# A change to a kernel

A Trainium2 kernel in raw Bass. Each change is traced through the code before it is run; then its result is given, and at the end why.

## The inputs

From the reference program:

~~~python
kernel_name = 'mk_lm_tower_d1_tok_ids256_r4_1c4cf9'
~~~

The reference program's inputs, by name, type and shape:

~~~text
x: int32 [8, 256]
L0_tok_byte_embed: float32 [64, 32]
L0_tok_channel_embed: float32 [4, 32]
L0_tok_start_token: float32 [32]
L0_tok_in_w: float32 [64, 32]
L0_tok_in_b: float32 [64]
L0_tok_conv_w: float32 [6, 64, 64, 3]
L0_tok_conv_b: float32 [6, 64]
L0_tok_pw_w: float32 [6, 64, 64]
L0_tok_pw_b: float32 [6, 64]
L0_tok_out1_w: float32 [64, 64]
L0_tok_out1_b: float32 [64]
L0_tok_out2_w: float32 [64, 64]
L0_tok_out2_b: float32 [64]
L0_attn_Q: float32 [8, 64, 64]
L0_attn_E: float32 [8, 64, 64]
L0_ffn_ln1_w: float32 [64]
L0_ffn_ln2_w: float32 [64]
L0_ffn_wq: float32 [64, 64]
L0_ffn_wk: float32 [32, 64]
L0_ffn_wv: float32 [32, 64]
L0_ffn_wo: float32 [64, 64]
L0_ffn_router_w: float32 [8, 64]
L0_ffn_w1: float32 [8, 170, 64]
L0_ffn_w2: float32 [8, 64, 170]
L0_ffn_w3: float32 [8, 170, 64]
~~~

## The kernel

This version passes the check below. Parts that the changes do not touch are left out, as marked.

~~~python
import concourse.bass as bass
from concourse import mybir
from contextlib import ExitStack
import numpy as np
B, T, C, V, EMB = 8, 256, 64, 64, 32
LAYERS, TAPS, PAD = 6, 3, 64
HEADS = 8
NH, NKV, HD = 4, 2, 16
NE, HID, MAIN = 8, 170, 128
REM = HID - MAIN
PAIRS, TILES, P = 4, 16, 128
RC = 3
# ... lines 13 to 18 left out
ATT_SCALE, FFN_SCALE, HH_SCALE = 64.0, 16.0, 4.0
def tower(nc, x, tcn_w, tcn_b, out2_b, emb, in_b, attn_q, attn_e, qkv_w, wo_t, ln1, ln2, router,
          w1m, w1r, w3m, w3r, w2m, w2r, cos_t, sin_t, out):
    f32, f16, bf16, i32 = mybir.dt.float32, mybir.dt.float16, mybir.dt.bfloat16, mybir.dt.int32
# ... lines 23 to 27 left out
    with ctx:
        def sb(name, shape, dt=f32):
            return ctx.enter_context(nc.sbuf_tensor(name, shape, dt))
        def sem(name):
            return ctx.enter_context(nc.semaphore(name))
        banks = ctx.enter_context(nc.psum_tensor("bank", [P, 8, 512], f32))
        bank = [banks[:, i, :] for i in range(8)]
# ... lines 35 to 57 left out
        ident16 = sb("ident16", [P, P], f16)
        identb = sb("identb", [P, P], bf16)
        trimul = sb("trimul", [P, 64])
# ... lines 61 to 64 left out
        L = sb("L", [P, TILES, V])
        h = sb("h", [P, TILES, V])
        cen = sb("cen", [P, 2, 4, V])
        sqr = sb("sqr", [P, 2, 4, V])
# ... lines 69 to 83 stand in the diff
        hh = shared[:, 0:RING * 512].rearrange("p (j c) -> p j c", j=RING)
        hhx = shared[:, RING * 512:RING * 512 + CH * 512].bitcast(f16) \
            .rearrange("p (j w c) -> p j w c", j=CH, w=2)
        qT = sb("qT", [P, 2, 4, 512])
        oT = sb("oT", [P, 2, 4, P])
        oTx = sb("oTx", [P, 2, 2, 4, P], f16)
        ewx = sb("ewx", [P, 2, 4, C], f16)
# ... lines 91 to 95 left out
        WOH = 2 * C + 2
# ... lines 97 to 102 left out
        rot = sb("rot", [P, 4, 96])
        qst = sb("qst", [P, 2, 4, 6, 6, HD], bf16)
# ... lines 105 to 142 left out
        names = ["ld_tok", "ld_emb", "ld_tcn0", "ld_tcn1", "ld_lns", "ld_attn", "ld_ffn", "ld_w1", "ld_w3", "ld_w2", "stored", "wlow_ready", "high_cast", "lns_ready",
                 "gchain", "consts", "memz", "bd_zero", "vchain", "embc_ready", "table_ps", "table_ready",
# ... lines 145 to 153 stand in the diff
                 "rexp_ready", "gate_ready", "a_ps", "b_ps", "sil_ready", "hh_ready", "w2_ps", "mix_ready",
# ... lines 155 to 161 stand in the diff
        GATE_STEPS = ((3, 4, 6), (14, 15, 16), (25, 26, 27), (30, 31, 34))
        ROUTE_BANK = ((1, 0), (1, 0), (2, 256), (2, 288))
        A_BANK, B_BANK, DOWN_BANK, SUM_BANK, LAST_BANK = (0, 4), (3, 5), (6, 1), 2, (0, 7)
# ... lines 165 to 171 left out
        def _(sp):
# ... lines 173 to 216 left out
            for n_ in range(NH):
                c0 = WOH * (n_ // 2) + C * (n_ % 2)
# ... lines 219 to 226 left out
        def _(pool):
            n = [0]
            def link(ins):
                n[0] += 1
                ins.then_inc(S["gchain"], 1)
                pool.wait_ge(S["gchain"], n[0])
            made = [0]
            def const(ins):
                made[0] += 1
                ins.then_inc(S["consts"], 1)
                pool.wait_ge(S["consts"], made[0])
# ... lines 238 to 266 left out
            link(nc.gpsimd.memset(trimul[:, :], 1.0))
            for half in range(2):
                q = slice(64 * half, 64 * half + 64)
                const(nc.gpsimd.affine_select(out=trimul[q, :], in_=trimul[q, :], compare_op=ALU.is_ge, fill=0.0, base=0,
# ... lines 271 to 279 stand in the diff
                const(nc.gpsimd.affine_select(out=m[:, :, :], in_=m[:, :, :], compare_op=ALU.is_ge, fill=NEG, base=0,
# ... lines 281 to 290 left out
            def split(dst, src, ready):
                link(nc.gpsimd.tensor_copy(dst[:, :, 0, :], src))
                nc.gpsimd.tensor_tensor(dst[:, :, 1, :], src, dst[:, :, 0, :], ALU.subtract).then_inc(S[ready], 1)
            def inverse_root(dst, src, p, before, ready):
                g4 = slice(4 * p, 4 * p + 4)
                pool.wait_ge(S[before], p + 1)
# ... lines 297 to 300 left out
            def first_split(p):
# ... lines 302 to 308 stand in the diff
                nc.gpsimd.tensor_tensor(h[:, g4, :], L[:, g4, :], stat[:, 1, g4].unsqueeze(2)
                                        .to_broadcast([P, 4, V]), ALU.subtract).then_inc(S["h_ready"], 1)
            def variance2_root(p):
                inverse_root(12, 11, p, "var2_ready", "rstd2_ready")
# ... lines 313 to 318 left out
            def square2_root(p):
                inverse_root(6, 5, p, "q1_ready", "rinv_ready")
            def second_split(p):
                pool.wait_ge(S["hr_ready"], p + 1)
                if p:
                    pool.wait_ge(S["trh_ps"], p)
                split(shlB[:, :, :, :], hrB[:, :, :], "hsplit_ready")
            def third_root(p):
                inverse_root(8, 7, p, "ss_ready", "r2_ready")
            def third_split(p):
# ... lines 329 to 335 stand in the diff
                link(nc.gpsimd.tensor_tensor(m[:, :, 0:2, :], m[:, :, 0:2, :], m[:, :, 2:4, :], ALU.add))
# ... lines 337 to 344 left out
            def low_part(u):
# ... lines 346 to 348 left out
                    pool.wait_ge(S["w2_ps"], 16 * (n_ - 1) + 4 * FREED[i] + 4)
# ... lines 350 to 370 stand in the diff
                qk = rq[:, :, 0:96]
# ... lines 372 to 378 left out
                nc.gpsimd.tensor_scalar(vaug[:, TILES - 4:TILES, :, 0:HD],
                                        rq[:, :, 96:128].rearrange("p a (n e) -> p a n e", e=HD), 1.0 / FFN_SCALE,
                                        None, ALU.mult).then_inc(S["v2_ready"], 1)
                pool.wait_ge(S["v2_ready"], 1)
            first_parts = [0]
            def pair_parts(p):
# ... lines 385 to 395 left out
                r6 = rope[:, :, :].rearrange("p a (n e) -> p a n e", e=HD)
                t6 = rot[:, :, :].rearrange("p a (n e) -> p a n e", e=HD)
                d_ = qst[:, p % 2, :, :, :, :]
                q_, k_ = slice(0, 4), slice(4, 6)
# ... lines 400 to 405 left out
            def pair_copies(p):
                d_ = qst[:, p % 2, :, :, :, :]
                q_, k_ = slice(0, 4), slice(4, 6)
# ... lines 409 to 413 left out
            def low_rows(g):
                pool.wait_ge(S["o_high"], g + 1)
                nc.gpsimd.tensor_tensor(oTx[:, g % 2, 1, :, :], oT[:, g % 2, :, :], oTx[:, g % 2, 0, :, :],
                                        ALU.subtract).then_inc(S["o_low"], 1)
                pool.wait_ge(S["o_low"], g + 1)
            for g in range(TILES):
                p, s = g // 4, g % 4
                if g:
# ... lines 422 to 440 stand in the diff
            pair_parts(2)
            second_split(3)
# ... lines 443 to 472 left out
        def _(act):
# ... lines 474 to 533 left out
            def exponentials(p):
                act.wait_ge(S["lsub_ready"], p + 1)
                if p >= 2:
# ... lines 537 to 590 stand in the diff
                    act.wait_ge(S["e_ps"], g - 1)
                nc.scalar.copy(oTx[:, g % 2, 0, :, :], oT[:, g % 2, :, :]).then_inc(S["o_high"], 1)
            def h_rows(p):
                act.wait_ge(S["trh_ps"], p + 1)
                nc.scalar.copy(hTs[:, 4 * p:4 * p + 4, :].rearrange("p a b -> p (a b)"),
                               bank[QKV_BANK[p]][:, 0:256].bitcast(f16)).then_inc(S["hTs_ready"], 1)
            def stacked(g):
# ... lines 598 to 603 stand in the diff
            q_out(0, 2)
            q_out(0, 3)
            outer_out(0)
            exponentials(0)
# ... lines 608 to 636 stand in the diff
                act.wait_ge(S["p2_ps"], 3 * b + u + 1)
# ... lines 638 to 641 left out
            def y_rows(b):
# ... lines 643 to 645 left out
                nc.scalar.copy(yT[:, b % 2, :], bank[7][:, 0:T]).then_inc(S["yT_ready"], 1)
# ... lines 647 to 658 left out
            def second_copies():
                d_ = qst[:, 1, :, :, :, :]
                q_, k_ = slice(0, 4), slice(4, 6)
# ... lines 662 to 718 left out
        def _(dve):
            n = [0]
            def link(ins):
                n[0] += 1
                ins.then_inc(S["vchain"], 1)
                dve.wait_ge(S["vchain"], n[0])
# ... lines 725 to 824 left out
            def ln0_b(p):
                centre(p, L[:, 4 * p:4 * p + 4, :], cen[:, p % 2], sqr[:, p % 2], 3, "var_ready")
# ... lines 827 to 830 left out
            def ln0_c(p):
                g4 = slice(4 * p, 4 * p + 4)
# ... lines 833 to 843 stand in the diff
            def mask_omega(g):
# ... lines 845 to 859 stand in the diff
                if p:
                    dve.wait_ge(S["hr_ready"], p)
                centre(p, h[:, 4 * p:4 * p + 4, :], cenB[:, :, :], sqrB[:, :, :], 11, "var2_ready")
            def last_centre():
                g4 = slice(TILES - 4, TILES)
                h_ = h[:, g4, :]
                dve.wait_ge(S["hr_ready"], 3)
# ... lines 867 to 886 left out
            def ln2_c(p):
                g4 = slice(4 * p, 4 * p + 4)
                dve.wait_ge(S["rstd2_ready"], p + 1)
                link(V_.tensor_tensor(xf[:, g4, :], cenB[:, :, :], bc4(stat[:, 12, g4]), ALU.mult))
                link(V_.tensor_tensor(stat[:, 10, g4], stat[:, 12, g4], stat[:, 12, g4], ALU.mult))
                link(V_.tensor_tensor(stat[:, 10, g4], stat[:, 10, g4], stat[:, 9, g4], ALU.mult))
                V_.tensor_scalar(stat[:, 5, g4], stat[:, 10, g4], 1.0 / V, 1e-6, ALU.mult, ALU.add) \
                    .then_inc(S["q1_ready"], 1)
            def ln2_d(p):
                g4 = slice(4 * p, 4 * p + 4)
                dve.wait_ge(S["rinv_ready"], p + 1)
                if p:
                    dve.wait_ge(S["hsplit_ready"], p)
                V_.tensor_tensor(hrB[:, :, :], xf[:, g4, :], bc4(stat[:, 6, g4]), ALU.mult) \
                    .then_inc(S["hr_ready"], 1)
            def rotary(p):
                dve.wait_ge(S["qkv_ps"], p + 1)
                if p == 2:
                    dve.wait_ge(S["parts1_ready"], 6)
                src = bank[QKV_BANK[p]][:, :].rearrange("p (a c) -> p a c", a=4)
                qk = src[:, :, 0:96]
                for d in range(2):
                    def half(ap, k):
# ... lines 910 to 943 stand in the diff
            last_residual(2)
            last_residual(3)
            logits_out(0)
            dve.wait_ge(S["logits_read"], 1)
            ln0_b(0)
            ln0_a(0)
# ... lines 950 to 957 stand in the diff
            ln0_a(1)
            ln0_b(1)
# ... lines 960 to 972 stand in the diff
                if g == 6:
# ... lines 974 to 1003 stand in the diff
                d_ = nms[:, b % 2, :, 0:3 * NH].rearrange("p a (n k) -> p a n k", k=3)
# ... lines 1005 to 1009 left out
                V_.tensor_tensor(d_[:, :, :, 2], r_, d_[:, :, :, 1], ALU.subtract).then_inc(S["nms_ready"], 1)
# ... lines 1011 to 1016 left out
            def shares(b):
# ... lines 1018 to 1020 left out
                for half, b_ in enumerate((2, 7)):
                    heads = slice(2 * half, 2 * half + 2)
# ... lines 1023 to 1209 left out
        def _(pe):
            def mm(out_, l_, r_, a, z, skip=False):
                return nc.tensor.matmul(out_, l_, r_, start=a, stop=z, skip_group_check=skip)
# ... lines 1213 to 1289 left out
            def prep(p):
                pe.wait_ge(S["s_ready"], p + 1)
                pe.wait_ge(S["consts"], 3)
# ... lines 1293 to 1299 stand in the diff
                                            s2[:, p % 2, a, :, :].rearrange("p a b -> p (a b)"), identf[:, :])
                r.then_inc(S["tr32_ps"], 1)
# ... lines 1302 to 1383 stand in the diff
                    r = nc.tensor.transpose(b_[:, 64 * a:64 * a + 64].bitcast(f16),
                                            shlB[:, a, :, :].rearrange("p a b -> p (a b)"), ident16[:, :])
                r.then_inc(S["trh_ps"], 1)
            def qkv(p):
                pe.wait_ge(S["hTs_ready"], p + 1)
# ... lines 1389 to 1394 left out
                r.then_inc(S["qkv_ps"], 1)
            def stack(g):
                p = g // 4
                if p >= 2:
                    pe.wait_ge(S["parts2_ready"], 6 * (p - 1))
                elif p == 1:
# ... lines 1401 to 1409 stand in the diff
                    pe.wait_ge(S["rq_ready"], 1)
                for n_ in range(6):
                    r = nc.tensor.transpose(bank[stack_bank(g)][0:96, 64 * n_:64 * n_ + 64].bitcast(bf16),
                                            qst[:, p % 2, g % 4, n_, :, :].rearrange("p a b -> p (a b)"),
                                            identb[:, :])
                r.then_inc(S["stk_ps"], 1)
            def scores_for_max(b, u):
# ... lines 1417 to 1429 stand in the diff
                        r = mm(o[:, P * n_:P * n_ + P], qkT[:, 2 * b, n_, :], qkT[:, 2 * b, NH + n_ // 2, :],
# ... lines 1431 to 1438 left out
            def max_rows(b):
# ... lines 1440 to 1442 left out
                if b == 0:
                    pe.wait_ge(S["stk_ready"], 3)
# ... lines 1445 to 1447 left out
                r.then_inc(S["nmT_ps"], 1)
            def scores_shifted(b, u):
# ... lines 1450 to 1456 stand in the diff
                    pe.wait_ge(S["exp2_ready"], U - 1)
                o = bank[5 + U % 2]
# ... lines 1459 to 1473 left out
            def values(b):
                pe.wait_ge(S["exp2_ready"], 3 * b + 3)
                if b < 6:
                    pe.wait_ge(S["v_ready"], b // 2 + 1)
# ... lines 1478 to 1484 stand in the diff
                for n_ in range(NH):
                    o = bank[7][32 * n_:32 * n_ + 32, 0:T]
                    c0 = T * (n_ % 2)
# ... lines 1488 to 1491 left out
            def out_rows(b):
                pe.wait_ge(S["yT_ready"], b + 1)
# ... lines 1494 to 1500 stand in the diff
                        r = mm(bank[b_][:, WOH * a:WOH * a + WOH], yT[rows_, b % 2, P * a:P * a + P],
                               wo_sb[rows_, c0:c0 + WOH], True, True)
                r.then_inc(S["wo_ps"], 1)
            def f_transposed(p, b_):
                pe.wait_ge(S["fsplit_ready"], p + 1)
                if p == 0:
                    pe.wait_ge(S["stk_ready"], TILES)
                elif p == 1:
                    pe.wait_ge(S["rexp_in"], 1)
                elif p == 2:
                    pe.wait_ge(S["ym_ready"], TILES)
                else:
                    pe.wait_ge(S["rexp_in"], 3)
# ... lines 1514 to 1520 stand in the diff
                c_ = ROUTE_BANK[p][1]
# ... lines 1522 to 1534 left out
            query(0, 3)
            outer_sums(0)
            omega(0)
# ... lines 1538 to 1567 stand in the diff
            project(TILES - 1)
            rows(2)
# ... lines 1570 to 1612 left out
            def down(n_, k, t_):
# ... lines 1614 to 1625 left out
                parts = ((0, 0), (0, 1), (1, 0))
# ... lines 1627 to 1730 left out
def kernel(**inputs):
# ... lines 1732 to 1749 left out
    scale = _np.repeat(_np.array([0.25] * NH + [1.0] * NKV, _np.float32), HD)[None] / FFN_SCALE
    cos_t = (_np.tile(_np.cos(ang), (1, NH + NKV)) * scale).astype(_np.float32)
    sin_t = (_np.tile(_np.sin(ang) * sign, (1, NH + NKV)) * scale).astype(_np.float32)
# ... lines 1753 to 1759 stand in the diff
        "router": t["ffn_router_w"].T,
# ... lines 1761 to 1775 left out
~~~

## The check

Each version is built for the chip and then run in the instruction-level simulator with its race detector on. The run must end, and the outputs must be finite and agree with the reference within bounds. A version can fail by a data race, a semaphore race, a deadlock, NaN or inf, wrong values, a read of memory that it has not written, or a refusal by the build. The simulator fills memory that was never written with NaN and refuses most reads of bytes that still belong to an earlier tile.

## Change 1, to the kernel above

~~~diff
--- before.py
+++ after.py
@@ -69,15 +69,14 @@
         ex = sb("ex", [P, 2, 4, V])
         stat = sb("stat", [P, 16, TILES])
         s2 = sb("s2", [P, 2, 4, 2, V])
-        shl = sb("shl", [P, 2, 4, 4, V], f16)
+        shl = sb("shl", [P, 2, 4, 2, V], f16)
         qw = sb("qw", [P, 4, P])
         qwh = sb("qwh", [P, 2, 4, P], f16)
         ew = sb("ew", [P, 4, C])
         sTs = sb("sTs", [P, TILES, P], f16)
         shared = sb("shared", [P, 12288])
-        bdT = shared[:, 0:4096].rearrange("p (n u) -> p n u", u=P)
-        bdS = shared[:, 4096:8192].rearrange("p (n u) -> p n u", u=P)
-        bdM = shared[:, 8192:11264].rearrange("p (b k u) -> p b k u", k=3, u=P)
+        sTd = shared[:, 0:1024].rearrange("p (x t) -> p x t", x=2)
+        Ms = shared[:, 1024:1792].rearrange("p (x b k u) -> p x b k u", x=2, k=3, u=C)
         om = shared[:, 11264:12288].rearrange("p (a c) -> p a c", a=2)
         rq = shared[:, 8704:9216].rearrange("p (a c) -> p a c", c=P)
         RING = 6
@@ -145,9 +144,9 @@
                  "pads_ready", "ids_ready", "ids_ps", "selb_ready", "x0_ready", "onehot_ready", "emb_ps", "x_ready", "conv_ps", "hid_ready", "out_gelu", "pw_ps", "pw_gelu",
                  "out1_ps", "logits_ps", "logits_read", "lsub_ready", "exp_ready", "lsum_ready", "ln_ready",
                  "var_ready", "rstd_ready", "s_ready", "shl0_ready", "shl_ready", "h_ready", "tr32_ps", "tr16_ps",
-                 "sTs_ready", "twice_ready", "bdT_ready", "bdS_ready", "bdS0_ready", "twice0_ready", "M_ps", "M_ready", "q_ps", "q_ready", "om_ps",
+                 "sTs_ready", "turned_ready", "carried_ps", "M_ps", "M_ready", "q_ps", "q_ready", "om_ps",
                  "om_ready", "o_ps", "o_ready", "o_high", "o_low", "e_ps", "h2_ready", "cen3_ready", "var2_ready", "rstd2_ready",
-                 "q1_ready", "rinv_ready", "hr_ready", "hsplit_ready", "rq_ready", "v2_ready", "parts1_ready", "copies1_ready", "trh_ps", "hTs_ready", "qkv_ps", "rope_ready",
+                 "q1_ready", "rinv_ready", "hr_ready", "hsplit_ready", "rq_ready", "v2_ready", "parts0_ready", "copies0_ready", "parts1_ready", "copies1_ready", "trh_ps", "hTs_ready", "qkv_ps", "rope_ready",
                  "parts2_ready", "v_ready", "split_ready", "stk_ps", "stk_ready", "p1_ps", "max_ready", "nms_ready",
                  "nmT_ps", "nmT_ready", "p2_ps", "exp2_ready", "y_ps", "yT_ready", "wo_ps", "x2_ready", "ym_ready",
                  "ss_ready", "r2_ready", "fs_ready", "fsplit_ready", "trf_ps", "fTs_ready", "rt_ps", "rexp_in",
@@ -155,7 +154,8 @@
                  "sum_ps", "added", "odd_mixed", "last_acc", "last_odd", "fin_ready", "wts_ready", "w1cast", "w2_scaled", "w2_cast", "hx_ready", "hi_ready", "lo_ready",
                  "wt_zero_low", "wt_zero_high"]
         S = {n: sem(n) for n in names}
-        QKV_BANK = (5, 5, 2, 1)
+        QKV_BANK = (3, 3, 7, 1)
+        QUERY_BANK = ((2, 3, 2, 3), (3, 0, 3, 0), (3, 0, 3, 0), (0, 0, 0, 1))
         STACK_B = {(1, 0): 6, (1, 1): 7, (2, 1): 8, (2, 2): 9, (3, 0): 10, (3, 1): 11, (4, 1): 12, (4, 2): 13,
                    (5, 0): 14, (5, 1): 15}
         RMS_SQUARE, RMS_ROWS = {4: 0, 5: 1, 7: 2}, {5: 0, 6: 1, 8: 2}
@@ -271,9 +271,6 @@
                                         pattern=[[1, 64]], channel_multiplier=-1))
             const(nc.gpsimd.memset(neghalf[:, :], -0.5))
             pool.wait_ge(S["onehot_ready"], PAIRS)
-            const(nc.gpsimd.memset(bdT[:, :, :], 0.0))
-            const(nc.gpsimd.memset(bdS[:, :, :], 0.0))
-            const(nc.gpsimd.memset(bdM[:, :, :, :], 0.0))
             for m in (mask_t, mask_s):
                 link(nc.gpsimd.memset(m[:, :, :], 0.0))
             for m, sgn in ((mask_t, -1), (mask_s, 1)):
@@ -302,7 +299,7 @@
                 pool.wait_ge(S["s_ready"], p + 1)
                 if p >= 2:
                     pool.wait_ge(S["M_ps"], p - 1)
-                split(shl[:, p % 2, :, 1:3, :], s2[:, p % 2, :, 0, :], "shl_ready")
+                split(shl[:, p % 2, :, :, :], s2[:, p % 2, :, 0, :], "shl_ready")
             def first_h(p):
                 g4 = slice(4 * p, 4 * p + 4)
                 pool.wait_ge(S["ln_ready"], 1)
@@ -329,7 +326,7 @@
                 pool.wait_ge(S["fs_ready"], p + 1)
                 if p >= 2:
                     pool.wait_ge(S["trf_ps"], p - 1)
-                split(shl[:, p % 2, :, 1:3, :], s2[:, p % 2, :, 0, :], "fsplit_ready")
+                split(shl[:, p % 2, :, :, :], s2[:, p % 2, :, 0, :], "fsplit_ready")
             def head_sum(b):
                 pool.wait_ge(S["ym_ready"], 2 * b + 2)
                 m = ym[:, b % 2, :, :, :]
@@ -350,21 +347,7 @@
                 nc.gpsimd.tensor_tensor(hhx[:, i, 1, :], hh[:, u % RING, :], hhx[:, i, 0, :],
                                         ALU.subtract).then_inc(S["lo_ready"], 1)
                 pool.wait_ge(S["lo_ready"], u + 1)
-            def first_twice():
-                pool.wait_ge(S["shl0_ready"], 1)
-                nc.gpsimd.tensor_copy(shl[:, 0, :, 0:4:3, :], shl[:, 0, :, 1:3, :]).then_inc(S["twice0_ready"], 1)
-                pool.wait_ge(S["twice0_ready"], 1)
-            def first_chunk_rows():
-                pool.wait_ge(S["s_ready"], 1)
-                for i, (src, dst) in enumerate(((0, 0), (1, 1), (0, 1), (1, 0))):
-                    sq = slice(64 * src, 64 * src + 64)
-                    dq = slice(64 * dst, 64 * dst + 64)
-                    o = bdS[dq, 0:8, dq].rearrange("p (a cc) i -> p a cc i", cc=2)[:, :, src, :]
-                    nc.gpsimd.tensor_copy(o, s2[sq, 0, :, dst, :]).then_inc(S["bdS0_ready"], 1)
-                    pool.wait_ge(S["bdS0_ready"], i + 1)
             variance_root(0)
-            first_twice()
-            first_chunk_rows()
             variance_root(1)
             def last_rotary():
                 pool.wait_ge(S["rq_ready"], 1)
@@ -422,19 +405,20 @@
                     low_rows(g - 1)
                 if s == 0 and p + 1 < PAIRS:
                     first_split(p + 1)
+                if s == 0 and p >= 2:
+                    second_split(p - 2)
                 if g == 4:
                     first_h(0)
                 if s == 1 and p:
                     first_h(p)
-                    if p:
-                        variance2_root(p - 1)
                 if s == 2 and p:
-                    square2_root(p - 1)
+                    variance2_root(p - 1)
                 if s == 3:
                     if p:
-                        second_split(p - 1)
+                        square2_root(p - 1)
                     if p + 2 < PAIRS:
                         variance_root(p + 2)
+            second_split(2)
             low_rows(TILES - 1)
             pair_parts(1)
             last_roots()
@@ -537,54 +521,31 @@
                     act.wait_ge(S["lsum_ready"], p - 1)
                 nc.scalar.activation(ex[:, p % 2, :, :], L[:, 4 * p:4 * p + 4, :], ACT.Exp) \
                     .then_inc(S["exp_ready"], 1)
-            def chunk_rows(p):
-                act.wait_ge(S["s_ready"], p + 1)
-                act.wait_ge(S["consts"], 9)
-                for src in range(2):
-                    for dst in range(2):
-                        sq = slice(64 * src, 64 * src + 64)
-                        dq = slice(64 * dst, 64 * dst + 64)
-                        o = bdS[dq, 8 * p:8 * p + 8, dq].rearrange("p (a cc) i -> p a cc i", cc=2)[:, :, src, :]
-                        r = nc.scalar.copy(o, s2[sq, p % 2, :, dst, :])
-                r.then_inc(S["bdS_ready"], 1)
-            def rows_twice(p):
-                act.wait_ge(S["shl_ready"], p)
-                nc.scalar.copy(shl[:, p % 2, :, 0:4:3, :], shl[:, p % 2, :, 1:3, :]) \
-                    .then_inc(S["twice_ready"], 1)
             def turned_rows(p):
                 act.wait_ge(S["tr32_ps"], p + 1)
-                for hf in range(2):
-                    q = slice(64 * hf, 64 * hf + 64)
-                    r = nc.scalar.copy(bdT[q, 8 * p:8 * p + 8, q], bank[0][q, :].rearrange("p (a u) -> p a u", u=64))
-                    if p == 0 and hf == 0:
-                        sixteen_turned(p)
-                r.then_inc(S["bdT_ready"], 1)
-                if p:
-                    sixteen_turned(p)
+                nc.scalar.copy(sTd[:, p % 2, :], bank[0][:, :]).then_inc(S["turned_ready"], 1)
             def sixteen_turned(p):
                 act.wait_ge(S["tr16_ps"], p + 1)
                 nc.scalar.copy(sTs[:, 4 * p:4 * p + 4, :].rearrange("p a b -> p (a b)"),
                                bank[1][:, 0:256].bitcast(f16)).then_inc(S["sTs_ready"], 1)
             def outer_out(p):
                 act.wait_ge(S["M_ps"], p + 1)
-                for hf in range(2):
-                    q = slice(64 * hf, 64 * hf + 64)
-                    r = nc.scalar.copy(bdM[q, 2 * p:2 * p + 2, :, q],
-                                       bank[1][q, 0:384].rearrange("p (b k j) -> p b k j", b=2, k=3))
-                r.then_inc(S["M_ready"], 1)
+                nc.scalar.copy(Ms[:, p % 2, :, :, :].rearrange("p b k j -> p (b k j)"), bank[1][:, 0:384]) \
+                    .then_inc(S["M_ready"], 1)
             def q_out(p, a):
                 act.wait_ge(S["q_ps"], 4 * p + a + 1)
                 if p == 0 and a == 0:
                     act.wait_ge(S["wlow_ready"], 2)
                 if p >= 2:
                     act.wait_ge(S["o_ps"], 4 * (p - 1))
-                nc.scalar.mul(qT[:, p % 2, a, :], bank[2 + a % 2][:, :], 1.0 / ATT_SCALE).then_inc(S["q_ready"], 1)
+                nc.scalar.mul(qT[:, p % 2, a, :], bank[QUERY_BANK[p][a]][:, :], 1.0 / ATT_SCALE) \
+                    .then_inc(S["q_ready"], 1)
             def o_out(g):
                 act.wait_ge(S["o_ps"], g + 1)
                 if g >= 2:
                     act.wait_ge(S["o_low"], g - 1)
                 nc.scalar.mul(oT[:, g % 2, :, :].rearrange("p a (cc t) -> p cc a t", cc=2),
-                              bank[6][:, :].rearrange("p (cc a t) -> p cc a t", cc=2, a=4), 1.0 / ATT_SCALE) \
+                              banks[:, 6:8, 0:256].rearrange("p cc (a t) -> p cc a t", a=4), 1.0 / ATT_SCALE) \
                     .then_inc(S["o_ready"], 1)
                 act.wait_ge(S["o_ready"], g + 1)
                 if g >= 2:
@@ -598,6 +559,14 @@
                 act.wait_ge(S["stk_ps"], g + 1)
                 nc.scalar.copy(qkT[:, g, :, :].rearrange("p a b -> p (a b)"),
                                bank[stack_bank(g)][0:96, 0:384].bitcast(bf16)).then_inc(S["stk_ready"], 1)
+            def first_copies():
+                d_ = qst[:, 0, :, :, :, :]
+                q_, k_ = slice(0, 4), slice(4, 6)
+                for heads, dst, src, parts in ((q_, 1, 0, 1), (q_, 2, 0, 1), (k_, 3, 0, 1), (k_, 5, 0, 1), (q_, 4, 3, 2),
+                                               (k_, 4, 1, 3)):
+                    act.wait_ge(S["parts0_ready"], parts)
+                    nc.scalar.copy(d_[:, :, heads, dst, :], d_[:, :, heads, src, :]).then_inc(S["copies0_ready"], 1)
+            sixteen_turned(0)
             turned_rows(0)
             q_out(0, 0)
             q_out(0, 1)
@@ -608,29 +577,30 @@
             exponentials(1)
             for g in range(TILES):
                 p, s = g // 4, g % 4
-                if s == 3 and p + 1 < PAIRS:
+                if s == 2 and p + 1 < PAIRS:
+                    q_out(p + 1, 0)
+                o_out(g)
+                if s == 1 and p + 1 < PAIRS:
+                    sixteen_turned(p + 1)
+                    turned_rows(p + 1)
+                if s == 1 and p >= 2:
+                    h_rows(p - 2)
+                if g == 13:
+                    first_copies()
+                if s == 2 and p + 1 < PAIRS:
+                    q_out(p + 1, 1)
+                    outer_out(p + 1)
+                    q_out(p + 1, 2)
                     q_out(p + 1, 3)
-                o_out(g)
                 if g == 2:
                     exponentials(2)
                     exponentials(3)
                 if g == 3:
                     act.wait_ge(S["lsum_ready"], PAIRS)
                     nc.scalar.activation(stat[:, 1, :], stat[:, 0, :], ACT.Ln).then_inc(S["ln_ready"], 1)
-                if s == 0 and p + 1 < PAIRS:
-                    chunk_rows(p + 1)
-                if s == 0 and p >= 2:
-                    h_rows(p - 2)
-                if s == 1 and p + 1 < PAIRS:
-                    rows_twice(p + 1)
-                    turned_rows(p + 1)
-                if s == 2 and p + 1 < PAIRS:
-                    q_out(p + 1, 0)
-                    q_out(p + 1, 1)
-                    outer_out(p + 1)
-                    q_out(p + 1, 2)
-                if p == PAIRS - 1:
-                    stacked(s)
+                if g >= TILES - 2:
+                    stacked(2 * (g - TILES + 2))
+                    stacked(2 * (g - TILES + 2) + 1)
                 if g == 11:
                     nc.scalar.activation(warm[:, :], vcol[:, :], ACT.Exp)
             def probs(b, u):
@@ -833,11 +803,7 @@
                 dve.wait_ge(S["rstd_ready"], p + 1)
                 if p >= 2:
                     dve.wait_ge(S["shl_ready"], max(p - 2, 1))
-                    dve.wait_ge(S["M_ps"], p - 1)
-                    if p == 2:
-                        dve.wait_ge(S["bdS0_ready"], 4)
-                    else:
-                        dve.wait_ge(S["bdS_ready"], p - 2)
+                    dve.wait_ge(S["o_ps"], 4 * (p - 1))
                 V_.tensor_tensor(s2[:, p % 2, :, :, :], cen[:, p % 2, :, :].unsqueeze(2).to_broadcast([P, 4, 2, V]),
                                  stat[:, 4, g4].unsqueeze(2).unsqueeze(2).to_broadcast([P, 4, 2, V]), ALU.mult) \
                     .then_inc(S["s_ready"], 1)
@@ -845,15 +811,15 @@
                 dve.wait_ge(S["om_ps"], g + 1)
                 if g >= 2:
                     dve.wait_ge(S["o_ps"], g - 1)
-                V_.tensor_tensor(om[:, g % 2, :].rearrange("p (a t) -> p a t", t=64),
-                                 bank[4][:, :].rearrange("p (a t) -> p a t", t=64),
-                                 trimul[:, :].unsqueeze(1).to_broadcast([P, 8, 64]), ALU.mult) \
+                V_.tensor_tensor(om[:, g % 2, :].rearrange("p (x j t) -> p x j t", x=2, t=64),
+                                 banks[:, 4:6, 0:256].rearrange("p x (j t) -> p x j t", t=64),
+                                 trimul[:, :].unsqueeze(1).unsqueeze(1).to_broadcast([P, 2, 4, 64]), ALU.mult) \
                     .then_inc(S["om_ready"], 1)
             def ln2_a(p):
                 g4 = slice(4 * p, 4 * p + 4)
                 dve.wait_ge(S["e_ps"], 4 * p + 4)
                 dve.wait_ge(S["h_ready"], p + 1)
-                V_.tensor_tensor(h[:, g4, :], h[:, g4, :], bank[7][:, 0:256].rearrange("p (a c) -> p a c", a=4),
+                V_.tensor_tensor(h[:, g4, :], h[:, g4, :], bank[2][:, 0:256].rearrange("p (a c) -> p a c", a=4),
                                  ALU.add).then_inc(S["h2_ready"], 1)
                 dve.wait_ge(S["h2_ready"], p + 1)
             def ln2_b(p):
@@ -910,34 +876,27 @@
                         return ap.rearrange("p a (n two e) -> p a n two e", two=2, e=8)[:, :, :, k, :]
                     link(V_.tensor_tensor(half(rot[:, :, :], d), half(qk, 1 - d), half(sin4[:, :, :], d), ALU.mult))
                 link(V_.tensor_tensor(qk, qk, cos4[:, :, :], ALU.mult))
-                dve.wait_ge(S["consts"], 13)
+                dve.wait_ge(S["consts"], 10)
                 V_.tensor_scalar(vaug[:, 4 * p:4 * p + 4, :, 0:HD],
                                  src[:, :, 96:128].rearrange("p a (n e) -> p a n e", e=HD), 1.0 / FFN_SCALE, None,
                                  ALU.mult)
                 V_.tensor_tensor(rope[:, :, :], qk, rot[:, :, :], ALU.add).then_inc(S["v_ready"], 1)
                 dve.wait_ge(S["v_ready"], p + 1)
-            def exact_parts(p):
-                if p >= 2:
-                    dve.wait_ge(S["stk_ps"], 4 * (p - 1))
+            def exact_parts():
                 r6 = rope[:, :, :].rearrange("p a (n e) -> p a n e", e=HD)
                 t6 = rot[:, :, :].rearrange("p a (n e) -> p a n e", e=HD)
-                d_ = qst[:, p % 2, :, :, :, :]
-                link(V_.tensor_copy(d_[:, :, :, 0, :], r6))
+                d_ = qst[:, 0, :, :, :, :]
+                V_.tensor_copy(d_[:, :, :, 0, :], r6).then_inc(S["parts0_ready"], 1)
+                dve.wait_ge(S["parts0_ready"], 1)
                 link(V_.tensor_tensor(t6, r6, d_[:, :, :, 0, :], ALU.subtract))
-                link(V_.tensor_copy(d_[:, :, 0:4, 3, :], t6[:, :, 0:4, :]))
-                link(V_.tensor_copy(d_[:, :, 4:6, 1, :], t6[:, :, 4:6, :]))
-            def exact_parts_end(p):
-                t6 = rot[:, :, :].rearrange("p a (n e) -> p a n e", e=HD)
-                d_ = qst[:, p % 2, :, :, :, :]
-                V_.tensor_tensor(d_[:, :, 0:4, 5, :], t6[:, :, 0:4, :], d_[:, :, 0:4, 3, :], ALU.subtract)
-                V_.tensor_tensor(d_[:, :, 4:6, 2, :], t6[:, :, 4:6, :], d_[:, :, 4:6, 1, :], ALU.subtract)
-                V_.tensor_copy(d_[:, :, 0:4, 1, :], d_[:, :, 0:4, 0, :])
-                V_.tensor_copy(d_[:, :, 0:4, 2, :], d_[:, :, 0:4, 0, :])
-                V_.tensor_copy(d_[:, :, 0:4, 4, :], d_[:, :, 0:4, 3, :])
-                V_.tensor_copy(d_[:, :, 4:6, 3, :], d_[:, :, 4:6, 0, :])
-                V_.tensor_copy(d_[:, :, 4:6, 5, :], d_[:, :, 4:6, 0, :])
-                V_.tensor_copy(d_[:, :, 4:6, 4, :], d_[:, :, 4:6, 1, :]).then_inc(S["split_ready"], 1)
-                dve.wait_ge(S["split_ready"], min(p, 2) + 1)
+                V_.tensor_copy(d_[:, :, 0:4, 3, :], t6[:, :, 0:4, :]).then_inc(S["parts0_ready"], 1)
+                V_.tensor_copy(d_[:, :, 4:6, 1, :], t6[:, :, 4:6, :]).then_inc(S["parts0_ready"], 1)
+                dve.wait_ge(S["parts0_ready"], 3)
+                V_.tensor_tensor(d_[:, :, 0:4, 5, :], t6[:, :, 0:4, :], d_[:, :, 0:4, 3, :], ALU.subtract) \
+                    .then_inc(S["split_ready"], 1)
+                V_.tensor_tensor(d_[:, :, 4:6, 2, :], t6[:, :, 4:6, :], d_[:, :, 4:6, 1, :], ALU.subtract) \
+                    .then_inc(S["split_ready"], 1)
+                dve.wait_ge(S["split_ready"], 2)
             dve.wait_ge(S["ld_tcn1"], 80)
             last_residual(0)
             last_residual(1)
@@ -950,8 +909,8 @@
             logits_out(1)
             ln0_c(0)
             dve.wait_ge(S["s_ready"], 1)
-            link(V_.tensor_copy(shl[:, 0, :, 1, :], s2[:, 0, :, 0, :]))
-            V_.tensor_tensor(shl[:, 0, :, 2, :], s2[:, 0, :, 0, :], shl[:, 0, :, 1, :], ALU.subtract) \
+            link(V_.tensor_copy(shl[:, 0, :, 0, :], s2[:, 0, :, 0, :]))
+            V_.tensor_tensor(shl[:, 0, :, 1, :], s2[:, 0, :, 0, :], shl[:, 0, :, 0, :], ALU.subtract) \
                 .then_inc(S["shl0_ready"], 1)
             logits_out(2)
             logits_out(3)
@@ -960,13 +919,14 @@
             dve.wait_ge(S["consts"], 6)
             for g in range(TILES):
                 p, s = g // 4, g % 4
-                if g not in (11, 15):
-                    mask_omega(g)
+                mask_omega(g)
                 if g == 1:
                     ln0_a(2)
                     exp_sum(0)
                     exp_sum(1)
                     ln0_a(3)
+                if g == 2:
+                    ln0_b(2)
                 if g == 3:
                     exp_sum(2)
                     exp_sum(3)
@@ -974,30 +934,26 @@
                     link(V_.memset(nms[:, :, :, :], 0.0))
                 if s == 0 and p + 1 < PAIRS:
                     ln0_c(p + 1)
+                if g == 12:
+                    exact_parts()
+                if s == 0 and p >= 2 or g == 5:
+                    ln2_a(p - 1)
                 if s == 1 and p:
-                    ln2_a(p - 1)
                     ln2_b(p - 1)
-                if s == 2:
-                    if p:
-                        ln2_c(p - 1)
-                    if p >= 2:
-                        mask_omega(g + 1)
-                        ln2_d(p - 1)
-                        rotary(p - 2)
-                if s == 3:
-                    if p == 1:
-                        ln2_d(0)
-                    if p + 2 < PAIRS:
-                        ln0_b(p + 2)
-                    if p == 2:
-                        exact_parts(0)
-                        exact_parts_end(0)
+                if s == 2 and p:
+                    ln2_c(p - 1)
+                if s == 3 and p:
+                    ln2_d(p - 1)
+                if s == 3 and p >= 2:
+                    rotary(p - 2)
+                if g == 7:
+                    ln0_b(3)
             def row_max(b):
                 for u in range(3):
                     dve.wait_ge(S["p1_ps"], 3 * b + u + 1)
                     g, h0, nh = (2 * b, 0, 4) if u == 0 else (2 * b + 1, 2 * (u - 1), 2)
                     V_.tensor_reduce(nmx[:, g, h0:h0 + nh],
-                                     bank[3 + (3 * b + u) % 2][:, :].rearrange("p (n s) -> p n s", n=nh),
+                                     bank[4 - (3 * b + u) % 2][:, :].rearrange("p (n s) -> p n s", n=nh),
                                      AX, ALU.max, negate=True).then_inc(S["max_ready"], 1)
                 dve.wait_ge(S["max_ready"], 3 * b + 3)
                 src, r_ = nmx[:, 2 * b:2 * b + 2, :], nmr[:, b % 2, :, :]
@@ -1293,7 +1249,8 @@
                 if p == 0:
                     pe.wait_ge(S["out_gelu"], 2)
                 else:
-                    pe.wait_ge(S["bdT_ready"], p)
+                    pe.wait_ge(S["turned_ready"], p)
+                    pe.wait_ge(S["q_ready"], 4 * p)
                     pe.wait_ge(S["M_ready"], p)
                 for a in range(4):
                     r = nc.tensor.transpose(bank[0][:, P * a:P * a + P],
@@ -1302,82 +1259,104 @@
                 pe.wait_ge(S["shl_ready" if p else "shl0_ready"], max(p, 1))
                 for a in range(4):
                     r = nc.tensor.transpose(bank[1][:, 64 * a:64 * a + 64].bitcast(f16),
-                                            shl[:, p % 2, a, 1:3, :].rearrange("p a b -> p (a b)"), ident16[:, :])
+                                            shl[:, p % 2, a, :, :].rearrange("p a b -> p (a b)"), ident16[:, :])
                 r.then_inc(S["tr16_ps"], 1)
             def outer_sums(p):
                 pe.wait_ge(S["sTs_ready"], p + 1)
-                if p == 0:
-                    pe.wait_ge(S["twice0_ready"], 1)
-                else:
-                    pe.wait_ge(S["twice_ready"], p)
                 for hf in range(2):
                     for k in range(3):
-                        o = bank[1][:, 64 * (3 * hf + k):64 * (3 * hf + k) + 64]
+                        c0 = 64 * (3 * hf + k)
                         parts = [(2 * hf, 64 if k == 0 else P)] + ([(2 * hf + 1, 64)] if k == 2 else [])
                         prods = [(a, rows, x_, w_) for a, rows in parts for x_, w_ in ((0, 0), (0, 1), (1, 0))]
                         for i, (a, rows, x_, w_) in enumerate(prods):
-                            r = mm(o, shl[0:rows, p % 2, a, 2 * x_:2 * x_ + 2, :].rearrange("p a b -> p (a b)"),
-                                   shl[0:rows, p % 2, a, 1 + w_, :], i == 0, i == len(prods) - 1)
+                            for cols_ in (lo_, hi_):
+                                r = mm(bank[1][cols_, c0:c0 + 64], shl[0:rows, p % 2, a, x_, :],
+                                       shl[0:rows, p % 2, a, w_, :], i == 0, i == len(prods) - 1, True)
                 r.then_inc(S["M_ps"], 1)
             def query(p, a):
                 pe.wait_ge(S["sTs_ready"], p + 1)
                 if p == 0 and a == 0:
                     pe.wait_ge(S["wts_ready"], 1)
                     pe.wait_ge(S["out_gelu"], PAIRS)
-                if 4 * p + a >= 2:
-                    pe.wait_ge(S["q_ready"], 4 * p + a - 1)
+                if p == 0 and a >= 2:
+                    pe.wait_ge(S["q_ready"], a - 1)
+                if p in (1, 2):
+                    if a == 1:
+                        pe.wait_ge(S["turned_ready"], p + 1)
+                    else:
+                        pe.wait_ge(S["q_ready"], 4 * p + max(a - 1, 0))
+                if p == 3:
+                    if a == 0:
+                        pe.wait_ge(S["turned_ready"], 4)
+                    elif a == 3:
+                        pe.wait_ge(S["M_ready"], 4)
+                    else:
+                        pe.wait_ge(S["q_ready"], 4 * p + a)
                 rhs = sTs[:, 4 * p:4 * p + 4, :].rearrange("p a b -> p (a b)")
                 for w in range(2):
-                    r = mm(bank[2 + a % 2][:, :], qwh[:, w, a, :], rhs, w == 0, w == 1)
+                    r = mm(bank[QUERY_BANK[p][a]][:, :], qwh[:, w, a, :], rhs, w == 0, w == 1)
                 r.then_inc(S["q_ps"], 1)
             def omega(g):
                 p = g // 4
                 pe.wait_ge(S["q_ready"], 4 * p + 4)
-                pe.wait_ge(S["bdT_ready"], p + 1)
+                pe.wait_ge(S["turned_ready"], p + 1)
                 if g == 0:
-                    pe.wait_ge(S["logits_read"], 1)
+                    pe.wait_ge(S["logits_read"], 2)
                 if g >= 1:
                     pe.wait_ge(S["om_ready"], g)
-                for cc in range(2):
+                for x, rows_ in enumerate((lo_, hi_)):
+                    for cc, cols_ in enumerate((lo_, hi_)):
+                        t0 = P * (g % 4) + 64 * cc
+                        r = mm(bank[4 + x][cols_, 0:256].rearrange("p (j t) -> p j t", j=4),
+                               sTd[rows_, p % 2, t0:t0 + 64], qT[rows_, p % 2, :, t0:t0 + 64], True, True, True)
+                r.then_inc(S["om_ps"], 1)
+            def carried(g, phase):
+                p = g // 4
+                if phase == 0:
+                    pe.wait_ge(S["M_ready"], p + 1)
+                    if g == 0:
+                        pe.wait_ge(S["logits_read"], 4)
+                    else:
+                        pe.wait_ge(S["o_ready"], g)
+                else:
+                    pe.wait_ge(S["carried_ps"], 6 * (g // 2) + (6 if g % 2 else 2))
+                for x, rows_ in enumerate((lo_, hi_)):
+                    cc = (1 - x, x)[phase]
+                    k = 2 * (g % 2) + cc
+                    if k == 0:
+                        continue
+                    first = phase == 0
                     t0 = P * (g % 4) + 64 * cc
-                    r = mm(bank[4][:, 256 * cc:256 * cc + 256].rearrange("p (a t) -> p a t", a=4),
-                           bdT[:, 2 * g + cc, :], qT[:, p % 2, :, t0:t0 + 64], True, True)
-                r.then_inc(S["om_ps"], 1)
+                    q_ = qT[rows_, p % 2, :, t0:t0 + 64].rearrange("p (a h) t -> p a h t", h=2)
+                    for h2, cols_ in enumerate((lo_, hi_)):
+                        o = bank[6 + cc][cols_, P * x:P * x + P].rearrange("p (a t) -> p a t", a=2)
+                        r = mm(o, Ms[rows_, p % 2, (g // 2) % 2, k - 1, :], q_[:, :, h2, :], first, False, True)
+                        if phase == 0:
+                            r.then_inc(S["carried_ps"], 1)
             def attend(g):
                 p = g // 4
                 pe.wait_ge(S["om_ready"], g + 1)
-                if p == 0:
-                    pe.wait_ge(S["bdS0_ready"], 4)
-                else:
-                    pe.wait_ge(S["bdS_ready"], p)
-                pe.wait_ge(S["M_ready"], p + 1)
-                if g == 0:
-                    pe.wait_ge(S["logits_read"], 3)
-                if g >= 1:
-                    pe.wait_ge(S["o_ready"], g)
-                for cc in range(2):
-                    k = 2 * (g % 2) + cc
-                    o = bank[6][:, 256 * cc:256 * cc + 256]
-                    t0 = P * (g % 4) + 64 * cc
-                    r = mm(o, bdS[:, 2 * g + cc, :], om[:, g % 2, 256 * cc:256 * cc + 256], True, k == 0)
-                    if k:
-                        r = mm(o.rearrange("p (a t) -> p a t", a=4), bdM[:, g // 2, k - 1, :],
-                               qT[:, p % 2, :, t0:t0 + 64], False, True)
+                pe.wait_ge(S["s_ready"], p + 1)
+                for cc, rows_ in enumerate((lo_, hi_)):
+                    o_ = om[rows_, g % 2, :].rearrange("p (a h t) -> p a h t", h=2, t=64)
+                    for h2, cols_ in enumerate((lo_, hi_)):
+                        r = mm(bank[6 + cc][cols_, 0:256].rearrange("p (a t) -> p a t", a=4), s2[rows_, p % 2, g % 4, 0, :],
+                               o_[:, :, h2, :], 2 * (g % 2) + cc == 0, True, True)
                 r.then_inc(S["o_ps"], 1)
             def project(g):
                 pe.wait_ge(S["o_low"], g + 1)
                 if g == 0:
-                    pe.wait_ge(S["logits_read"], 4)
+                    pe.wait_ge(S["q_ready"], 3)
                 if g % 4 == 0 and g:
                     pe.wait_ge(S["h2_ready"], g // 4)
                 for a in range(4):
                     for n, (x_, w_) in enumerate(((0, 0), (0, 1), (1, 0))):
-                        r = mm(bank[7][:, 64 * (g % 4):64 * (g % 4) + 64], oTx[:, g % 2, x_, a, :], ewx[:, w_, a, :],
+                        r = mm(bank[2][:, 64 * (g % 4):64 * (g % 4) + 64], oTx[:, g % 2, x_, a, :], ewx[:, w_, a, :],
                                a == 0 and n == 0, a == 3 and n == 2)
                 r.then_inc(S["e_ps"], 1)
             def rows(p):
                 pe.wait_ge(S["hsplit_ready"], p + 1)
-                before = (("logits_read", 2), ("v_ready", 1), ("q_ready", TILES), ("stk_ready", 8))[p]
+                before = (("q_ready", 3 * PAIRS), ("v_ready", 1), ("o_ready", TILES), ("stk_ready", 8))[p]
                 pe.wait_ge(S[before[0]], before[1])
                 b_ = bank[QKV_BANK[p]]
                 for a in range(4):
@@ -1401,9 +1380,10 @@
                     pe.wait_ge(S["parts1_ready"], 6)
                     pe.wait_ge(S["copies1_ready"], 6)
                 else:
-                    pe.wait_ge(S["split_ready"], 1)
+                    pe.wait_ge(S["split_ready"], 2)
+                    pe.wait_ge(S["copies0_ready"], 6)
                 if g < 2:
-                    pe.wait_ge(S[("bdT_ready", "M_ready")[g]], PAIRS)
+                    pe.wait_ge(S["q_ready"], TILES)
                 else:
                     pe.wait_ge(S["stk_ready"], g - 1 if g < 4 else g)
                 if g == 8:
@@ -1417,13 +1397,13 @@
                 pe.wait_ge(S["stk_ready"], 2 * b + (1 if u == 0 else 2))
                 U = 3 * b + u
                 if U == 0:
-                    pe.wait_ge(S["consts"], 14)
-                    pe.wait_ge(S["q_ready"], TILES)
+                    pe.wait_ge(S["consts"], 11)
+                    pe.wait_ge(S["om_ready"], TILES)
                 if U == 1:
-                    pe.wait_ge(S["om_ready"], TILES)
+                    pe.wait_ge(S["v_ready"], 2)
                 if U >= 2:
                     pe.wait_ge(S["max_ready"], U - 1)
-                o = bank[3 + U % 2]
+                o = bank[4 - U % 2]
                 if u == 0:
                     mm(o[:, :], identb[:, :], mask_t[:, :, :].rearrange("p a b -> p (a b)"), True, False)
                     for n_ in range(NH):
@@ -1450,7 +1430,7 @@
                 pe.wait_ge(S["nmT_ready"], b + 1)
                 U = 3 * b + u
                 if U == 0:
-                    pe.wait_ge(S["v_ready"], 2)
+                    pe.wait_ge(S["om_ready"], TILES)
                 if U == 1:
                     pe.wait_ge(S["o_ready"], TILES)
                 if U >= 2:
@@ -1478,7 +1458,7 @@
                 else:
                     pe.wait_ge(S["v2_ready"], 1)
                 if b == 0:
-                    pe.wait_ge(S["h2_ready"], PAIRS)
+                    pe.wait_ge(S["v_ready"], 3)
                 else:
                     pe.wait_ge(S["yT_ready"], b)
                     pe.wait_ge(S["ym_ready"], 2 * b)
@@ -1494,7 +1474,7 @@
                 if b:
                     pe.wait_ge(S["ym_ready"], 2 * b)
                 else:
-                    pe.wait_ge(S["v_ready"], 3)
+                    pe.wait_ge(S["h2_ready"], PAIRS)
                     pe.wait_ge(S["ld_ffn"], 12 * 16)
                 for a in range(2):
                     for rows_, c0, b_ in ((lo_, 0, 2), (hi_, WOH, 7)):
@@ -1514,7 +1494,7 @@
                     pe.wait_ge(S["fin_ready"], 2)
                 for a in range(4):
                     r = nc.tensor.transpose(bank[b_][:, 64 * a:64 * a + 64].bitcast(f16),
-                                            shl[:, p % 2, a, 1:3, :].rearrange("p a b -> p (a b)"), ident16[:, :])
+                                            shl[:, p % 2, a, :, :].rearrange("p a b -> p (a b)"), ident16[:, :])
                 r.then_inc(S["trf_ps"], 1)
             def routed(p, b_):
                 pe.wait_ge(S["fTs_ready"], p + 1)
@@ -1538,30 +1518,30 @@
             pe.wait_ge(S["ld_attn"], 48)
             for g in range(TILES):
                 p, s = g // 4, g % 4
-                if s == 0 and p >= 2:
-                    rows(p - 2)
-                if s == 3 and p + 1 < PAIRS:
-                    query(p + 1, 3)
-                    attend(g)
-                    omega(g + 1)
-                else:
-                    if g + 1 < TILES:
-                        omega(g + 1)
-                    attend(g)
                 if s == 2 and p + 1 < PAIRS:
                     query(p + 1, 0)
-                    outer_sums(p + 1)
+                carried(g, 0)
+                if g + 1 < TILES:
+                    omega(g + 1)
+                carried(g, 1)
+                attend(g)
+                if s == 1 and p + 1 < PAIRS:
+                    prep(p + 1)
+                if s == 1 and p >= 2:
+                    rows(p - 2)
+                if s == 2 and p + 1 < PAIRS:
+                    query(p + 1, 1)
                 if g:
                     project(g - 1)
-                if s == 1 and p + 1 < PAIRS:
-                    prep(p + 1)
                 if s == 2 and p + 1 < PAIRS:
-                    query(p + 1, 1)
+                    outer_sums(p + 1)
                     query(p + 1, 2)
-                if s == 1 and p >= 2:
+                    query(p + 1, 3)
+                if g in (11, 14):
                     qkv(p - 2)
-                if p == PAIRS - 1:
-                    stack(s)
+                if g >= TILES - 2:
+                    stack(2 * (g - TILES + 2))
+                    stack(2 * (g - TILES + 2) + 1)
             scores_for_max(0, 0)
             scores_for_max(0, 1)
             scores_for_max(0, 2)
@@ -1753,7 +1733,7 @@
     arrs = {
         "x": a["x"], "tcn_w": tcn_w, "tcn_b": tcn_b, "out2_b": t["tok_out2_b"][None, :], "emb": emb,
         "in_b": t["tok_in_b"][None, :],
-        "attn_q": t["attn_Q"].transpose(1, 0, 2).reshape(C, HEADS * C),
+        "attn_q": t["attn_Q"].reshape(2, 4, C, C).transpose(2, 1, 0, 3).reshape(C, HEADS * C),
         "attn_e": t["attn_E"].transpose(0, 2, 1),
         "qkv_w": cat(t["ffn_wq"].T, t["ffn_wk"].T, t["ffn_wv"].T),
         "wo_t": t["ffn_wo"].T, "ln1": t["ffn_ln1_w"][:, None], "ln2": t["ffn_ln2_w"][:, None],
~~~

### Trace

1. Hunks in order.
- Buffers: `shl` shrinks from 4 to 2 copies. `bdT/bdS/bdM` become `sTd` (shared 0:1024) and `Ms` (1024:1792).
- Names: `turned_ready`, `carried_ps`, `parts0_ready`, `copies0_ready` come in; `bdT/bdS/twice` names go.
- Banks: `QKV_BANK` becomes (3,3,7,1); `QUERY_BANK` is new.
- Pool: three const memsets and the twice/chunk helpers go; the second LayerNorm roots and splits move.
- ACT: `turned_rows`, `outer_out`, `q_out`, `o_out` rewritten; `first_copies` added; loop reordered.
- DVE: `ln0_c` waits, `mask_omega` over banks 4-5, `ln2_a` from bank 2, `exact_parts`, loop reordered, `row_max` banks swapped.
- PE: `prep`, `outer_sums`, `query`, `omega`, new `carried`, `attend`, `project` in bank 2, `rows`, `stack`, scores, values, out waits, loop.
- Host: `attn_q` columns permuted.

2. Head layout. `reshape(2,4,C,C).transpose(2,1,0,3)` gives columns (j, x, c), so qT row half x, slot j holds head 4x+j. `omega` contracts `sTd[rows_]` with `qT[rows_]` into `bank[4 + x][cols_, 0:256]`. `mask_omega` writes `(x j t)`, which is head order 0..7. `attend` reads `(a h t)`, head 2a+h, into partition half h, slot a, so oT keeps the old order for the unchanged `ewx`. In `carried`, `(a h)` splits j into 2a'+h2 and writes columns 128x+64a'. That is head 4x+2a'+h2, slot 2x+a': the same place as `attend`. The layouts agree.

3. Is `sTd` s-transposed on both halves? `prep` transposes `s2[...a, :, :]` with both copies, 128 rows, so each half holds 64 channels. `Ms` needs M on both halves: `outer_sums` writes `bank[1][cols_, c0:c0 + 64]` for lo_ and hi_. Ms is 2·2·3·64 = 768 floats; the copy takes columns 0:384 on all partitions. Nothing is left unwritten.

4. Different row tiles in one bank, which the Trainium skill (PSUM) says collide. `omega`: row half x goes only to bank 4+x. `carried` phase 0: x=0 to bank 7, x=1 to bank 6; phase 1: x=0 to bank 6, x=1 to bank 7. Between them stands `pe.wait_ge(S["carried_ps"], ...)`. Even g gives 2 increments (k=0 skipped), odd g gives 4: g=0 waits 2, g=1 waits 6, g=2 waits 8, g=15 waits 48. Totals are 2, 6, 8, 48, exact. `attend` sends row half cc to bank 6+cc, the same pairing as phase 1. The next phase 0 waits `o_ready` g, after `o_ps`. No overlap is left.

5. Written bits. Odd g, bank 6: phase 0 x=1 starts, clearing the bank in both quadrants of each half, and writes 128:256. Phase 1 x=0 has start False on clear bits at 0:128, so it overwrites. `attend` then adds over 0:256. Even g: bank 6 has k=0, both carried parts skipped, and `attend` starts. Bank 7 is as in the odd case. In `outer_sums` the lo_ and hi_ groups interleave but lie in different quadrants, and one c0 ends before the next starts. Sums survive.

6. Query banks. Pair 0 (2,3,2,3): a=2 waits q_ready 1, a=3 waits 2. Pair 1 (3,0,3,0): a=0 waits 4, a=1 waits turned_ready 2 (bank 0 freed), a=2 waits 5, a=3 waits 6. Pair 3 (0,0,0,1): turned_ready 4, then 13, 14, then M_ready 4 for bank 1. `prep(p)` re-enters bank 0 after turned_ready p and q_ready 4p, and bank 1 after M_ready p. Each prior reader is covered.

7. Other bank hand-offs. `project(0)` in bank 2 waits q_ready 3, the reader of query(0,2); later groups wait h2_ready. `rows(0)` in bank 3 waits q_ready 12; `rows(1)` waits v_ready 1; `rows(2)` in bank 7 waits o_ready 16. Score U=0 in bank 4 waits om_ready 16, U=1 in bank 3 waits v_ready 2. Shifted U=0 in bank 5 waits om_ready 16. `values` in bank 7 waits v_ready 3, `out_rows` in bank 2 waits h2_ready 4. `omega(0)` needs logits 0-1 and `carried(0)` all four; the old waits place logits p in bank 4+p. `stack` 0 and 1 wait q_ready 16, which covers banks 0 and 1.

8. Rewritten buffers. `ln0_c(2)` waits o_ps 4, so `attend(3)` has read s2 slot 0; shl_ready 1 at p=3 covers the Pool read of slot 1. `sTd`, slot (p+1)%2, is rewritten after tr32_ps, later on PE than the last omega of pair p-1, and TensorE matmuls complete in order. `Ms` is the same through M_ps. `q_out(p)` waits o_ps 4(p-1). The shl slots wait M_ps p-1.

9. Deadlock, g=5. PE: `project(4)` waits h2_ready 1. DVE at g=5 runs `ln2_a(0)` after mask 5; it needs e_ps 4 (project(3), PE g=4) and h_ready 1 (Pool g=4, from ln_ready, ACT g=3). No circle.

10. g=7 and 8. DVE `ln2_d(0)` waits rinv_ready 1, Pool g=7 `square2_root(0)`, from q1_ready 1 at DVE g=6, from `variance2_root(0)` at Pool g=6. Pool's `variance_root(3)` then meets `ln0_b(3)` at DVE g=7. At g=8 `first_split(3)` waits s_ready 4, `ln0_c(3)`, which needs o_ps 8 from attend(7). `second_split(0)` follows. All earlier.

11. g=9 to 15. `rows(0)` at PE g=9, `h_rows(0)` at ACT g=9, `qkv(0)` at PE g=11, `rotary(0)` at DVE g=11 after mask 11; qkv(0) needs nothing of DVE beyond mask 11. `second_split(1)` at Pool g=12 waits trh_ps 1, met. `ln2_d(2)` at g=15 waits hsplit_ready 2, met at 12. `rows(1)` at 13, `qkv(1)` at 14, `rotary(1)` at 15. After the loop `second_split(2)` waits hr_ready 3 and trh_ps 2, both issued. It runs.

12. `exact_parts` and `first_copies`. The six copies q1,q2,k3,k5,q4,k4 match the removed ones. DVE, a strict FIFO, gives parts0_ready 1, 2, 3 for slot 0, q slot 3, k slot 1; the copies wait 1, 2, 3. `stack` waits split_ready 2 and copies0_ready 6. ACT runs the copies at g=13, before stack(0) at PE g=14. The rot and rope reuse by `rotary(1)` follows split_ready 2.

13. Const counts: three increments go; 13 becomes 10 and 14 becomes 11, while 6 and 3 precede the removed ones. Operands: mask and `o_out` use partition plus three dims; PSUM is read by DVE and ACT only. The definition of `lo_`/`hi_` is left out, though `out_rows` already names them in this scope. Any earlier uses of `shared` are left out too; the write of `sTd` follows the logits chain through s_ready and tr32_ps.

14. Weighing: no fault was found. The riskiest new access is the two row tiles meeting in banks 6 and 7, closed by the `carried_ps` wait with exact counts and by `o_ready`. The forecast is that it passes, with some doubt left for the unseen lines.

Verdict before the run: it passes the check (chance of passing: 83 in 100).

### Result

The version passed the check.

## Why change 1 passed

A near version failed with a data race:

~~~text
PsumBankConflict: PSUM bank conflict (core 0): PE WRITE(bank) and the earlier PE WRITE(bank) both use PSUM bank 7, partitions 0-31, and nothing orders them: the earlier instruction is PE instruction #303 and engine PE is only synchronized with PE instructions through #302. PSUM collision: two Tensor Engine matmuls from different row tiles (stationary operands at SBUF partitions 0 and 64, tiling mode 64x64) write the same PSUM bank quadrant (partitions 0-63 and 0-63) without ordering. The PE array runs different row tiles of one tiling mode concurrently; on trn2 this is NRT error 1004 (PSUM_COLLISION) at 4 or more fp32 columns per matmul and silently wrong sums at 1-2 columns.
[cut]
~~~

From that version to this one:

~~~diff
--- before.py
+++ after.py
@@ -145,5 +145,5 @@
                  "out1_ps", "logits_ps", "logits_read", "lsub_ready", "exp_ready", "lsum_ready", "ln_ready",
                  "var_ready", "rstd_ready", "s_ready", "shl0_ready", "shl_ready", "h_ready", "tr32_ps", "tr16_ps",
-                 "sTs_ready", "turned_ready", "M_ps", "M_ready", "q_ps", "q_ready", "om_ps",
+                 "sTs_ready", "turned_ready", "carried_ps", "M_ps", "M_ready", "q_ps", "q_ready", "om_ps",
                  "om_ready", "o_ps", "o_ready", "o_high", "o_low", "e_ps", "h2_ready", "cen3_ready", "var2_ready", "rstd2_ready",
                  "q1_ready", "rinv_ready", "hr_ready", "hsplit_ready", "rq_ready", "v2_ready", "parts0_ready", "copies0_ready", "parts1_ready", "copies1_ready", "trh_ps", "hTs_ready", "qkv_ps", "rope_ready",
@@ -1319,4 +1319,6 @@
                     else:
                         pe.wait_ge(S["o_ready"], g)
+                else:
+                    pe.wait_ge(S["carried_ps"], 6 * (g // 2) + (6 if g % 2 else 2))
                 for x, rows_ in enumerate((lo_, hi_)):
                     cc = (1 - x, x)[phase]
@@ -1329,5 +1331,7 @@
                     for h2, cols_ in enumerate((lo_, hi_)):
                         o = bank[6 + cc][cols_, P * x:P * x + P].rearrange("p (a t) -> p a t", a=2)
-                        mm(o, Ms[rows_, p % 2, (g // 2) % 2, k - 1, :], q_[:, :, h2, :], first, False, True)
+                        r = mm(o, Ms[rows_, p % 2, (g // 2) % 2, k - 1, :], q_[:, :, h2, :], first, False, True)
+                        if phase == 0:
+                            r.then_inc(S["carried_ps"], 1)
             def attend(g):
                 p = g // 4
~~~

The delicate place is `carried`, where the two row halves swap banks between phases. With `cc = (1 - x, x)[phase]`, phase 0 sends the half at partition 0 to bank 7 and, on odd g, the half at 64 to bank 6. Phase 1 sends the half at 64 to bank 7 and, on odd g, the half at 0 to bank 6.

The PSUM page of the Trainium skill states the rule that decides: two TensorE writes from different row tiles of one tiling mode must not meet in one bank and quadrant, and software must order them. Queue order alone does not. The `omega(g + 1)` between the phases waits only on values that say nothing of phase 0.

The near version lacked `carried_ps`. Its message names bank 7, two PE writes, stationary operands at partitions 0 and 64. The likely pair is the phase 0 and phase 1 matmuls of `carried`, first met at g=0.

Here each phase 0 matmul increments `carried_ps`, and phase 1 waits for `6 * (g // 2) + (6 if g % 2 else 2)`. An even g issues 2, because k=0 is skipped, and an odd g issues 4. The waits 2, 6, 8, up to 48 therefore need every phase 0 matmul. `attend` keeps phase 1's pairing of half and bank, and the next phase 0 waits on `o_ready`.

The trace in hindsight. Step 4 decided it: it put both row halves in banks 6 and 7, counted 2 and 4 increments, and closed the swap with the `carried_ps` wait. The recount gives the same 2, 6, 8 and 48.



Step 7 rested partly on left-out lines: the banks of the logits were inferred from old waits, and `stack_bank` is not printed. Step 13 said that `lo_`, `hi_` and any earlier uses of `shared` were left out. Its const counts also lean on unprinted increments. The pass settles these doubts for the check; a run on a chip is not shown.

To carry over. When a change splits matmuls into row halves that swap PSUM banks between phases, list row half, bank and quadrant for each matmul. Then require a semaphore wait, counted with skipped trips included, or an explicit drain, wherever a bank and quadrant passes from one half to the other in one tiling mode.
